# A change to a kernel

A Trainium2 kernel in Tile. Each change is traced through the code before it is run; then its result is given, and at the end why.

## The inputs

From the reference program:

~~~python
kernel_name = 'mk_gnn_ffn_d4_gnn_r8_af9ec4'
~~~

The reference program's inputs, by name, type and shape:

~~~text
x: float32 [384, 512]
src: int32 [6144]
dst: int32 [6144]
L0_gnn_Wv: float32 [512, 512]
L0_gnn_bv: float32 [512]
L0_gnn_Ww: float32 [1024, 1024]
L0_gnn_bw: float32 [1024]
L0_gnn_Wa: float32 [128, 1]
L0_gnn_ba: float32 [1]
L0_gnn_gamma: float32 [512]
L0_gnn_beta: float32 [512]
L1_gnn_W0: float32 [512, 512]
L1_gnn_b0: float32 [512]
L1_gnn_W1: float32 [512, 512]
L1_gnn_b1: float32 [512]
L1_gnn_W2: float32 [512, 512]
L1_gnn_b2: float32 [512]
L1_gnn_gn_weight: float32 [512]
L1_gnn_gn_bias: float32 [512]
L1_gnn_gn_mean_scale: float32 [512]
L1_ffn_w_up: float32 [256, 512]
L1_ffn_w_down: float32 [512, 256]
L2_gnn_W: float32 [512, 512]
L2_gnn_b: float32 [512]
L2_ffn_w_gating: float32 [512, 6]
L2_ffn_gamma: float32 [512]
L2_ffn_w1: float32 [6, 512, 256]
L2_ffn_w2: float32 [6, 256, 512]
L3_gnn_W_self: float32 [512, 512]
L3_gnn_W_neigh: float32 [512, 512]
L3_gnn_bias: float32 [512]
L3_gnn_gamma: float32 [512]
L3_gnn_beta: float32 [512]
L3_ffn_gate_w: float32 [64, 512]
L3_ffn_gate_b: float32 [64]
L3_ffn_w1: float32 [64, 512, 256]
L3_ffn_w3: float32 [64, 512, 256]
L3_ffn_w2: float32 [64, 256, 512]
~~~

## The kernel

This version passes the check below. Parts that the changes do not touch are left out, as marked.

~~~python
from contextlib import ExitStack
import concourse.bass as bass
import concourse.tile as tile
from concourse import mybir
from concourse._compat import with_exitstack
from concourse.ap import dram_disjoint_views
F32 = mybir.dt.float32
F16 = mybir.dt.float16
BF16 = mybir.dt.bfloat16
I32 = mybir.dt.int32
AF = mybir.ActivationFunctionType
OP = mybir.AluOpType
AX = mybir.AxisListType
P = 128
N = 384
NT = N // P
D = 512
KC = D // P
E = 6144
EC = E // P
H0 = 8
HD0 = D // H0
# ... lines 23 to 26 left out
NEG = -1.0e30
W_BUFS = 7
MORE = 4
PLACED = 3
STATIC = 7
SINGLES = 14
HALF = P // 2
FAR = 1.0e6
AHEAD = 4
GQ_BUFS = 8
FETCH = 7
LAG = 2
FILL = D
DIRECT = 2
BLOCKS = [(r,) for r in range(STATIC)]
_twos = [(r, r + 1) for r in range(SINGLES, 64, 2)]
for _r in range(STATIC, SINGLES):
    BLOCKS += _twos[:3] + [(_r,)]
    _twos = _twos[3:]
BLOCKS += _twos
GROUPS = [[(r,) for r in c] for c in (range(4), range(4, STATIC), range(STATIC, 11), range(11, SINGLES))]
_twos = [(r, r + 1) for r in range(SINGLES, 64, 2)]
GROUPS += [_twos[i:i + 5] for i in range(0, len(_twos), 5)]
class WeightStream:
    def __init__(self, loads, slots):
        self.loads, self.slots = loads, slots
        self.tiles, self.taken = [], 0
    def load(self, n=1):
        for _ in range(n):
            self.tiles.append(self.loads[len(self.tiles)]())
    def take(self, n=1, ahead=True):
        first, self.taken = self.taken, self.taken + n
        if ahead:
            self.load(max(0, min(len(self.loads), first + self.slots) - len(self.tiles)))
# ... lines 61 to 68 stand in the diff
                self.last = getattr(self.engine, name)(*args, **kwargs)
            return self.last
        return call
@with_exitstack
def gnn_ffn_kernel(ctx: ExitStack, tc: tile.TileContext, a, out: bass.AP):
    nc = tc.nc
    V, S, G, T = nc.vector, nc.scalar, nc.gpsimd, nc.tensor
    const = ctx.enter_context(tc.tile_pool(name="const", bufs=1))
    wpool = ctx.enter_context(tc.tile_pool(name="weights", bufs=W_BUFS))
    layers = ExitStack()
    act = layers.enter_context(tc.tile_pool(name="act", bufs=2, side="right"))
    rows = layers.enter_context(tc.tile_pool(name="rows", bufs=3, side="right"))
    sm = ctx.enter_context(tc.tile_pool(name="small", bufs=3))
    dram = ctx.enter_context(tc.tile_pool(name="dram", bufs=1, space=bass.MemoryType.DRAM))
    ps = ctx.enter_context(tc.tile_pool(name="ps", bufs=3, space=bass.MemoryType.PSUM))
    pt = ctx.enter_context(tc.tile_pool(name="pt", bufs=2, space=bass.MemoryType.PSUM))
    flip = [0]
    def evacuate(dst, src):
        flip[0] ^= 1
        if flip[0]:
            V.tensor_copy(dst, src)
        else:
            S.copy(dst, src)
    x = const.tile([P, NT, D], F32, name="x")
    for t in range(NT):
        (nc.scalar if t == 1 else nc.sync).dma_start(x[:, t, :], a["x"][t * P:(t + 1) * P, :])
    srci = const.tile([P, EC], I32, name="srci")
    dsti = const.tile([P, EC], I32, name="dsti")
    nc.scalar.dma_start(dsti, a["dst"].rearrange("(p c) -> p c", c=EC))
    nc.scalar.dma_start(srci, a["src"].rearrange("(p c) -> p c", c=EC))
    def load_kn(src, k, n, queue=nc.sync):
        def load():
            w = wpool.tile([P, 4 * D], F32, name="w8")
            v = w.rearrange("p (k n) -> p k n", k=k)
            queue.dma_start(v, src.rearrange("(k p) n -> p k n", p=P))
# ... lines 104 to 107 left out
            w = wpool.tile([P, 4 * D], F32, name="w8")
# ... lines 109 to 121 left out
    def load_expert(j, r):
        def load():
            with tc.issue_after(issued[-1].ins) if issued else ExitStack():
                e = r if r < STATIC else expert_of(order[0], r)
                own = j % (W_BUFS + MORE) < W_BUFS
                w = (wpool if own else more[0]).tile([P, 2, KC, 2 * P], F32, name="w8")
                for i, n in enumerate(("L3_ffn_w1", "L3_ffn_w3")):
                    last = nc.sync.dma_start(w[:, i], a[n][bass.ds(e, 1)].rearrange("o (p k) n -> p (o k) n", p=P))
                got = [w, None]
                second.append((own, e, got))
                while len(second) > (2 if j < E3 - 1 else 0):
                    own, e, to = second.pop(0)
                    to[1] = (late if own else more)[0].tile([P, 2, D], F32, name="w4")
                    last = nc.sync.dma_start(to[1], a["L3_ffn_w2"][bass.ds(e, 1)].rearrange("o (p k) n -> p (o k) n", p=P))
# ... lines 136 to 140 left out
    stream = WeightStream(
# ... lines 142 to 155 left out
    jp = const.tile([P, P], I32, name="jp")
    G.iota(jp, pattern=[[1, P]], base=0, channel_multiplier=-1)
    ident = const.tile([P, P], F32, name="ident")
    known = V.tensor_scalar(ident, jp, 0.0, None, op0=OP.is_equal)
    identb = const.tile([P, P], BF16, name="identb")
    V.tensor_scalar(identb, jp, 0.0, None, op0=OP.is_equal)
    before = const.tile([P, P], F32, name="before")
    V.tensor_scalar(before, jp, 0.0, None, op0=OP.is_lt)
    nodes = const.tile([P, N], F32, name="nodes")
    G.iota(nodes, pattern=[[1, N]], base=0, channel_multiplier=0, allow_small_or_imprecise_dtypes=True)
    down16 = const.tile([P, 16], F32, name="down16")
    G.iota(down16, pattern=[[-1, 16]], base=16, channel_multiplier=0, allow_small_or_imprecise_dtypes=True)
    up16 = const.tile([P, 16], F32, name="up16")
    G.iota(up16, pattern=[[1, 16]], base=0, channel_multiplier=0, allow_small_or_imprecise_dtypes=True)
    first8 = const.tile([P, 8, 8], F32, name="first8")
    G.iota(first8, pattern=[[-1, 8], [1, 8]], base=0, channel_multiplier=0, allow_small_or_imprecise_dtypes=True)
    V.tensor_scalar(first8, first8, 0.0, None, op0=OP.is_lt)
    trib = const.tile([P, P], BF16, name="trib")
    V.tensor_scalar(trib, jp, 0.0, None, op0=OP.is_gt)
    slots = const.tile([P, P], F32, name="slots")
    G.iota(slots, pattern=[[1, P]], base=1, channel_multiplier=0, allow_small_or_imprecise_dtypes=True)
    lane = const.tile([P, 1], F32, name="lane")
    G.iota(lane, pattern=[[0, 1]], base=1, channel_multiplier=1, allow_small_or_imprecise_dtypes=True)
    onesb = const.tile([P, P], BF16, name="onesb")
    V.memset(onesb, 1.0)
    ones = const.tile([P, P], F32, name="ones")
    V.memset(ones, 1.0)
    first_row = const.tile([64, 64], F32, name="first_row")
    V.tensor_scalar(first_row, nodes[:64, :64], -1.0, float(STATIC), op0=OP.mult, op1=OP.add)
    V.tensor_scalar(first_row, first_row, 0.0, 1000.0, op0=OP.max, op1=OP.mult)
    first_col = const.tile([64, 1], F32, name="first_col")
    V.tensor_scalar(first_col, lane[:64, :], -1.0, float(STATIC + 1), op0=OP.mult, op1=OP.add)
    V.tensor_scalar(first_col, first_col, 0.0, 1000.0, op0=OP.max, op1=OP.mult)
    eid = const.tile([64, 1], F32, name="eid")
# ... lines 190 to 195 stand in the diff
        return rooted
    def normalized(src, dst):
        st = sm.tile([P, 6], F32, name="st")
        mv = sm.tile([P, 2], F32, name="mv")
        rs = sm.tile([P, 1], F32, name="rs")
        V.bn_stats(st, src)
        V.bn_aggr(mv, st)
        rsqrt(rs, mv[:, 1:2], bias=eps)
        if dst is None:
            return mv[:, 0:1], rs
        return V.tensor_scalar(dst, src, mv[:, 0:1], rs, op0=OP.subtract, op1=OP.mult)
    def turn(src, xT, t, kc=KC, dt=F32):
        p = pt.tile([P, kc, P], dt, name="tp")
        for k in range(kc):
            T.transpose(p[:, k, :], src[:, k * P:(k + 1) * P], ident if dt == F32 else identb)
        return S.copy(xT[:, :, t * P:(t + 1) * P], p)
    def features(name="xT", kc=KC, dt=F32, pool=act, **kw):
        return pool.tile([P, kc, N], dt, name=name, **kw)
    def rows_tile():
        return act.tile([P, NT, D], F32, name="xn")
    def project(p, xT, t, w, kc=KC, start=True, stop=True):
        for k in range(kc):
            last = T.matmul(p, lhsT=xT[:, k, t * P:(t + 1) * P], rhs=w(k), start=start and k == 0,
                            stop=stop and k == kc - 1)
        return last
    def bc(v, shape, axis):
        return v.unsqueeze(axis).to_broadcast(shape)
    xn, xT = rows_tile(), features()
    with tc.issue_after(known.ins):
        for t in range(NT):
            normed = normalized(x[:, t, :], xn[:, t, :])
            started = turn(xn[:, t, :], xT, t)
    res = xn
    graph = layers.enter_context(tc.tile_pool(name="graph", bufs=1, side="right"))
    AT = graph.tile([P, NT, N], F32, name="AT")
# ... lines 231 to 233 left out
    mats = [dram.tile([N * N, H0], F32, name=f"mat{i}") for i in range(2)]
    attention = ExitStack()
    att = attention.enter_context(tc.tile_pool(name="att", bufs=1))
    vals = att.tile([P, NT, D], F32, name="vals")
    plin = att.tile([P, NT, H0], F32, name="plin")
    with ExitStack() as s1:
# ... lines 240 to 250 left out
        behind = ExitStack()
# ... lines 252 to 256 left out
        V.scalar_tensor_tensor(kidx, srcf, float(N), dstf, op0=OP.mult, op1=OP.add)
# ... lines 258 to 261 left out
        V.tensor_scalar(wa_lin, wa, 0.01, None, op0=OP.mult)
        wa_relu = one.tile([P, 2 * HD0], F32, name="wa_relu")
        V.tensor_scalar(wa_relu, wa, 0.99, None, op0=OP.mult)
# ... lines 265 to 268 left out
        heads = [P, H0, 2 * HD0]
# ... lines 270 to 276 left out
        hot = {}
# ... lines 278 to 288 left out
                pT = pt.tile([P, NT, P], BF16, name="tp")
# ... lines 290 to 294 left out
        for t in range(NT):
            sb = ep.tile([P, EL], F32, name="gq", bufs=GQ_BUFS)
            for cs in halves:
                p = ps.tile([P, D], F32, name="mm")
                shown = project(p, xT, t, lambda k: ww[k // 2][:, k % 2, cs])
# ... lines 300 to 304 left out
        for t in range(NT):
            with tc.issue_after(shown.ins), tc.issue_after(ended.ins):
                sb = ep.tile([P, EW], F32, name="gp", bufs=5)
                pp = wpool.tile([P, 4 * D], F32, name="w8")[:, :3 * D].bitcast(BF16).rearrange(
                    "p (i n) -> p i n", i=3)
                for h, cs in enumerate(halves):
                    p = ps.tile([P, D], F32, name="mm")
                    shown = project(p, xT, t, lambda k: ww[2 + k // 2][:, k % 2, cs])
# ... lines 313 to 325 left out
        with tc.tile_pool(name="pa", bufs=1, space=bass.MemoryType.PSUM) as pa:
            pc = [pa.tile([P, N], F32, name=f"pc{t}") for t in range(NT)]
# ... lines 328 to 342 left out
            sums, counts = {}, []
            def scatter(c):
                return G.indirect_dma_start(out=mats[c % 2],
                                     out_offset=bass.IndirectOffsetOnAxis(ap=kidx[:, c:c + 1], axis=0),
                                     in_=sums.pop(c), in_offset=None)
# ... lines 348 to 352 left out
                    z = [ps.tile([P, D], F32, name="mm") for h in range(2)]
# ... lines 354 to 373 left out
            for c in range(EC):
                behind = ExitStack()
# ... lines 376 to 386 left out
                if c + 1 < EC:
                    multi[c + 1] = multiplied(c + 1)
                    marks.append(counts[-1])
                gp, gq = fetched.pop(c)
                z = multi.pop(c)
                lin = ep.tile([P, H0], F32, name="lin8")
                V.tensor_copy(lin, gq[:, EW:])
                w8 = sums[c] = ep.tile([P, H0], F32, name="w8", bufs=6)
                wide = bc(wa_relu, [P, H0, 2 * HD0], 1)
                if z is None:
                    V.tensor_add(gp, gp, gq[:, :EW])
                    g3 = gp.rearrange("p (h k) -> p h k", h=H0)
                    done = V.scalar_tensor_tensor(g3, g3, 0.0, wide, op0=OP.max, op1=OP.mult)
                else:
                    relu = ep.tile([P, EW], F32, name="relu", bufs=2)
                    g3 = relu.rearrange("p (h k) -> p h k", h=H0)
                    HH = H0 // 2
                    for h in range(2):
                        c8 = slice(h * HH, (h + 1) * HH)
                        done = V.scalar_tensor_tensor(g3[:, c8, :], z[h].rearrange("p (h k) -> p h k", h=HH), 0.0,
                                                      wide[:, c8, :], op0=OP.max, op1=OP.mult)
                for h in range(by_scalar(c)):
                    j = ep.tile([P, 2 * HD0], F32, name="junk", bufs=2)
                    summed = S.activation(j, g3[:, h, :], AF.Identity, accum_out=w8[:, h:h + 1])
                marks.append(summed)
                with tc.issue_after(done.ins):
                    while later:
                        done = later.pop(0)()
                marks.append(done)
                added.append(g3[:, by_scalar(c):, :])
                later.append(lambda c=c, lin=lin: add_linear(c, lin))
                behind.close()
                if c in (4, 12, 20, 28):
                    with tc.issue_after(summed.ins):
                        stream.load()
                        if c == 4:
# ... lines 423 to 616 stand in the diff
    with tc.issue_after(started.ins):
        nc.scalar.dma_start(cols, a["L1_gnn_cols"])
    quant = ExitStack()
    qp = quant.enter_context(tc.tile_pool(name="quant", bufs=2))
    wq = qp.tile([P, 4 * D], BF16, name="wq", bufs=1)
    def ternary():
        w = stream.take()
        p = ps2.tile([P, 2], F32, name="acc")
        T.matmul(p, lhsT=ones, rhs=wscale, start=True, stop=True)
        V.tensor_scalar(wscale, p, 1.0 / (2 * D * P), 1e-5, op0=OP.mult, op1=OP.max)
        winv = sm.tile([P, 2], F32, name="winv")
        V.reciprocal(winv, wscale)
        for i in range(4):
            c = slice(i * D, (i + 1) * D)
            r = qp.tile([P, D], F32, name="rnd")
            V.tensor_scalar(r, w[:, c], winv[:, i // 2:i // 2 + 1], 1.0, op0=OP.mult, op1=OP.min)
# ... lines 633 to 639 stand in the diff
            pw = [ps.tile([P, D], F32, name="mm") for t in range(NT)]
            for k in range(KC):
                for t in range(NT):
# ... lines 643 to 649 stand in the diff
            p = ps2.tile([P, N], F32, name="acc")
            for s in range(NT):
                T.matmul(p, lhsT=xw[:, s, f * P:(f + 1) * P], rhs=SN[:, s, :], start=s == 0, stop=s == NT - 1)
            mean = sm.tile([P, 1], F32, name="mean")
            var = sm.tile([P, 1], F32, name="var")
            S.activation(hT[:, f, :], p, AF.Relu, bias=cols[:, i, f:f + 1], accum_out=mean)
            V.tensor_scalar(mean, mean, cols[:, 5, f:f + 1], 1.0 / N, op0=OP.mult, op1=OP.mult)
            V.tensor_scalar(hT[:, f, :], hT[:, f, :], mean, None, op0=OP.subtract)
            j = qp.tile([P, N], F32, name="sq")
            S.activation(j, hT[:, f, :], AF.Square, accum_out=var)
            rsqrt(var, var, bias=eps, scale=1.0 / N)
            V.tensor_mul(var, var, cols[:, 3, f:f + 1])
            V.tensor_scalar(hT[:, f, :], hT[:, f, :], var, cols[:, 4, f:f + 1], op0=OP.mult, op1=OP.add)
# ... lines 663 to 668 stand in the diff
    upq = wq[:, :2 * D].rearrange("p (k n) -> p k n", k=KC)
    downq = wq[:, 2 * D:].rearrange("p (k n) -> p k n", k=2)
    F1 = 2 * P
    less = const.tile([P, 1], F32, name="less")
    V.memset(less, -MAGIC)
    def quantized(src, q, i):
        big = sm.tile([P, 1], F32, name="big", bufs=6)
        V.tensor_reduce(big, src, AX.X, OP.max, apply_absolute_value=True)
        V.tensor_scalar(big, big, 1e-5, None, op0=OP.max)
        scale = sm.tile([P, 1], F32, name="scale")
        V.reciprocal(scale, big)
        V.tensor_scalar(scale, scale, 127.0, None, op0=OP.mult)
        r = qp.tile(list(src.shape), F32, name="rnd")
        V.tensor_scalar(r, src, scale, MAGIC, op0=OP.mult, op1=OP.add)
        S.activation(q, r, AF.Identity, bias=less)
        V.tensor_scalar(big, big, wscale[:, i:i + 1], 1.0 / 127.0, op0=OP.mult, op1=OP.mult)
        return big
    qT, q1T = features("qT", KC, BF16, qp), features("q1T", 2, BF16, qp)
    xn = rows_tile()
    qs, scales = [], []
    for t in range(NT):
        V.tensor_add(x[:, t, :], x[:, t, :], back[t])
        normalized(x[:, t, :], xn[:, t, :])
        qs.append(qp.tile([P, D], BF16, name="q", bufs=3))
        scales.append(quantized(xn[:, t, :], qs[t], 0))
    ups = []
    for t in range(NT):
        turn(qs[t], qT, t, KC, BF16)
        ups.append(ps2.tile([P, F1], F32, name="acc"))
        project(ups[t], qT, t, lambda k: upq[:, k, :])
    for t in range(NT):
        h1 = qp.tile([P, F1], F32, name="h1")
        V.tensor_scalar(h1, ups[t], scales[t], 127.0, op0=OP.mult, op1=OP.min)
        V.tensor_scalar(h1, h1, 0.0, MAGIC, op0=OP.max, op1=OP.add)
        V.tensor_scalar(h1, h1, MAGIC, None, op0=OP.subtract)
        qs[t] = qp.tile([P, F1], BF16, name="q1", bufs=3)
        scales[t] = quantized(h1, qs[t], 1)
    xn, xT = rows_tile(), features()
    for t in range(NT):
        turn(qs[t], q1T, t, 2, BF16)
        p = ps2.tile([P, D], F32, name="acc")
# ... lines 710 to 716 left out
    scaled = ExitStack()
# ... lines 718 to 723 left out
        p = ps.tile([P, D], F32, name="mm")
# ... lines 725 to 727 left out
    with tc.issue_after(shown.ins):
        gamma = row("L2_ffn_gamma")
    xn, xg = rows_tile(), rows_tile()
    for t in range(NT):
        p = ps2.tile([P, D], F32, name="acc")
# ... lines 733 to 735 left out
        S.activation(r, p, AF.Relu, scale=dis[:, t:t + 1])
# ... lines 737 to 740 left out
    moe = ctx.enter_context(tc.tile_pool(name="moe", bufs=2))
    def experts(xT, load, count, func, weights, weight):
        def hidden(e):
            gate, value, w2 = load()
# ... lines 745 to 747 left out
                p = ps.tile([P, N], F32, name="mm")
# ... lines 749 to 752 left out
                    p = ps.tile([P, N], F32, name="mm")
# ... lines 754 to 759 left out
                p = ps2.tile([P, D], F32, name="acc")
# ... lines 761 to 763 left out
        with tc.tile_pool(name="hidden", bufs=3) as hp:
            waiting = [hidden(0)]
            weights()
            for e in range(1, count):
                waiting.append(hidden(e))
                if e > 1:
                    output(e - 2, *waiting.pop(0))
            for e in (count - 2, count - 1):
                output(e, *waiting.pop(0))
# ... lines 773 to 779 left out
    xT = features()
# ... lines 781 to 791 left out
        p = ps2.tile([E2, N], F32, name="acc")
# ... lines 793 to 796 left out
        p = pt.tile([P, NT, E2], F32, name="tp")
# ... lines 798 to 807 left out
        V.tensor_tensor(comb, pr, bc(g1, sh6, 2), op=OP.is_equal)
        V.tensor_mul(comb, comb, bc(down16[:, :E2], sh6, 1))
        V.tensor_reduce(g2, comb, AX.X, OP.max)
        V.tensor_tensor(comb, comb, bc(g2, sh6, 2), op=OP.is_equal)
# ... lines 812 to 825 left out
    gamma, beta = row("L3_gnn_gamma"), row("L3_gnn_beta")
    b = row("L3_gnn_bias")
    xn, xT = rows_tile(), features()
# ... lines 829 to 833 left out
        p = ps.tile([P, D], F32, name="mm")
# ... lines 835 to 839 left out
    for t in range(NT):
        p = ps2.tile([P, D], F32, name="acc")
# ... lines 842 to 846 left out
        mean, rs = normalized(h, None)
        V.scalar_tensor_tensor(h, h, mean, gamma, op0=OP.subtract, op1=OP.mult)
# ... lines 849 to 852 left out
    xT = gT
# ... lines 854 to 862 left out
        p = ps.tile([P, E3], F32, name="mm")
# ... lines 864 to 882 left out
        V.tensor_scalar(rank, rank, 3.5, None, op0=OP.is_lt)
# ... lines 884 to 892 left out
    plain = T, V, S, G
    T, V, S, G = (InTurn(tc, engine) for engine in plain)
    layers.close()
    more.append(ctx.enter_context(tc.tile_pool(name="more", bufs=MORE, side="right", reuse_waits="tile")))
    stream.slots += MORE
    s3 = ExitStack()
    ex = s3.enter_context(tc.tile_pool(name="experts", bufs=2))
    pickb = moe.tile([P, NT, E3], BF16, name="pickb", bufs=1)
    V.tensor_copy(pickb, pick)
    prow = ps2.tile([E3, E3], F32, name="acc")
    for t in range(NT):
        T.matmul(prow, lhsT=onesb[:, :E3], rhs=pickb[:, t, :], start=t == 0, stop=t == NT - 1)
    pcol = ps2.tile([E3, 1], F32, name="acc")
    for t in range(NT):
        T.matmul(pcol, lhsT=pickb[:, t, :], rhs=onesb[:, 0:1], start=t == 0, stop=t == NT - 1)
    p = ps.tile([P, NT, E3], F32, name="mm")
    T.matmul(p, lhsT=trib, rhs=pickb, start=True, stop=False)
# ... lines 910 to 916 left out
    ahead = moe.tile([E3, E3], F32, name="ahead", bufs=1)
    V.scalar_tensor_tensor(ahead, crow, ccol, before[:E3, :E3], op0=OP.is_equal, op1=OP.mult)
    rankcol = moe.tile([E3, 1], F32, name="rankcol", bufs=1)
    V.scalar_tensor_tensor(ahead, crow, ccol, ahead, op0=OP.is_gt, op1=OP.add, accum_out=rankcol)
# ... lines 921 to 923 left out
    V.scalar_tensor_tensor(place0, p, 1.0, pick, op0=OP.add, op1=OP.mult)
    ordi = moe.tile([1, E3], I32, name="ordi", bufs=1)
    p = ps2.tile([1, E3], F32, name="acc")
    T.matmul(p, lhsT=eid, rhs=perm, start=True, stop=True)
# ... lines 928 to 934 left out
        p = pt.tile([P, KC, P], F32, name="tp")
# ... lines 936 to 951 left out
    for src in (place0, pick):
        p = (pt if src is place0 else ps).tile([E3, N], F32, name="tp" if src is place0 else "mm")
# ... lines 954 to 957 left out
    left = moe.tile([P, NT, E3], F32, name="left", bufs=1)
# ... lines 959 to 976 left out
    def choose(g):
        chosen[g] = []
        for b in GROUPS[g]:
# ... lines 980 to 984 left out
            else:
                src = place0 if b[0] < STATIC else place
# ... lines 987 to 990 left out
        p = ps.tile([P, len(blocks), 2, 6], F32, name="mm")
# ... lines 992 to 996 left out
    def table(g, p):
# ... lines 998 to 1004 left out
        src = ex.tile([P, n], I32, name=f"src{g}", bufs=1)
        dst = ex.tile([P, n], I32, name=f"dst{g}", bufs=1)
# ... lines 1007 to 1012 left out
        V.tensor_scalar(none, num, 0.0, FAR, op0=OP.is_equal, op1=OP.mult)
        V.scalar_tensor_tensor(node, num, -1.0, none, op0=OP.add, op1=OP.add)
        V.tensor_copy(src, node)
        V.scalar_tensor_tensor(none, num, 8.0, none, op0=OP.mult, op1=OP.add)
# ... lines 1017 to 1020 left out
        G.indirect_dma_start(out=rows_of[i % AHEAD], out_offset=None, in_=xnd,
                             in_offset=bass.IndirectOffsetOnAxis(ap=tables[BLOCKS[i]][0], axis=0),
                             bounds_check=N - 1, oob_is_err=False)
    def turned(i):
        p = pt.tile([P, KC, P], F32, name="tp")
# ... lines 1026 to 1034 left out
        p = ps.tile([P, 2, 2 * P], F32, name="mm")
# ... lines 1036 to 1043 left out
        p = pt.tile([P, 2, P], F32, name="tp")
# ... lines 1045 to 1047 left out
        hT = ex.tile([P, 2, P], F32, name="hT")
# ... lines 1049 to 1053 left out
        p = ps.tile([P, D], F32, name="mm") if direct else ps2.tile([P, D], F32, name="acc")
# ... lines 1055 to 1058 left out
        V.tensor_scalar(ye, p, tables[b][2], None, op0=OP.mult)
        if direct:
            return i, ye
        G.indirect_dma_start(out=shares[i % 4], out_offset=bass.IndirectOffsetOnAxis(ap=tables[b][1], axis=0),
                             in_=ye, in_offset=None, bounds_check=8 * N - 1, oob_is_err=False)
# ... lines 1064 to 1066 left out
            sums.extend(ps2.tile([P, D], F32, name="acc") for t in range(NT))
        to = moe.tile([P, N], F32, name="turn", bufs=2)
        V.tensor_scalar(to, nodes, tables[b][3], None, op0=OP.is_equal)
# ... lines 1070 to 1073 left out
    back = []
    def gathered_back(t):
        pool = more[0] if t == 0 else wpool
        parts_ = [(pool.tile([P, 4, D], F32, name="w8"), 4) for _ in range(2)]
# ... lines 1078 to 1093 left out
        for turn, dst in zip(turns, (place, weight)):
            p = ps.tile([P, NT, E3], F32, name="mm")
# ... lines 1096 to 1100 left out
        V.tensor_scalar(hasb, place, 0.5, None, op0=OP.is_gt)
        p = ps2.tile([P, E3], F32, name="acc")
# ... lines 1103 to 1105 left out
        V.scalar_tensor_tensor(most, p, float(N), limit, op0=OP.add, op1=OP.subtract)
# ... lines 1107 to 1109 left out
        turns.append(moe.tile([E3, N], F32, name="turn", bufs=2))
# ... lines 1111 to 1140 left out
        waiting = i, turned_hidden(hid), ws
# ... lines 1142 to 1166 left out
        others = [r[:, j, :] for r, m in others for j in range(m)]
# ... lines 1168 to 1172 left out
    T, V, S, G = plain
# ... lines 1174 to 1178 left out
        V.tensor_tensor(far, place, bc(limit, [P, NT, E3], 1), op=OP.is_gt)
        V.tensor_mul(far, far, weight)
        for r in range(E3):
            w = wpool.tile([P, 4 * D], F32, name="w8")
# ... lines 1183 to 1193 left out
                p = ps.tile([P, N], F32, name="mm")
# ... lines 1195 to 1197 left out
                p = ps.tile([P, N], F32, name="mm")
# ... lines 1199 to 1202 left out
                p = ps2.tile([P, D], F32, name="acc")
# ... lines 1204 to 1231 left out
~~~

## The check

Each version is built for the chip and then run in the instruction-level simulator with its race detector on. The run must end, and the outputs must be finite and agree with the reference within bounds. A version can fail by a data race, a semaphore race, a deadlock, NaN or inf, wrong values, a read of memory that it has not written, or a refusal by the build. The simulator fills memory that was never written with NaN and refuses most reads of bytes that still belong to an earlier tile. Tile gives a tile its slot at its first write; tiles of one tag take their slots in the order in which the code first writes them, while other ready work may be reordered; a deadlock over slots is found when the kernel is built. The race detector takes semaphore waits and drains, with what follows from them, as order. Queue order serves between TensorE's matmuls and transposes, except in the row-tile case below; on another engine it does not order a compute instruction's write after an earlier compute instruction's read, whatever the distance. It also counts as data races, when nothing orders them, two engines on one PSUM bank and 32-partition quadrant, reads included; two matmuls from different row tiles of one tiling mode into one bank and quadrant; and two Pool instructions in which different Q7 cores both read or both write the same 16 partitions, the cores being counted from each operand's start partition. A wait on an engine's compute instruction covers its earlier compute instructions. Most reads of SBUF or PSUM bytes last written under another tensor's name are refused, padding included.

## Change 1, to the kernel above

~~~diff
--- before.py
+++ after.py
@@ -61,8 +61,8 @@
         got = self.tiles[first:first + n]
         return got if n > 1 else got[0]
 class InTurn:
-    def __init__(self, tc, engine):
-        self.tc, self.engine, self.last = tc, engine, None
+    def __init__(self, tc, engine, last=None):
+        self.tc, self.engine, self.last = tc, engine, last
     def __getattr__(self, name):
         def call(*args, **kwargs):
             with self.tc.issue_after(self.last.ins) if self.last is not None else ExitStack():
@@ -190,6 +190,8 @@
     V.tensor_scalar(eid, lane[:64, :], -1.0, None, op0=OP.add)
     eps = const.tile([P, 1], F32, name="eps")
     V.memset(eps, LN_EPS)
+    less_half = const.tile([P, 1], F32, name="less_half")
+    V.memset(less_half, -0.5)
     def rsqrt(dst, src, bias=0.0, scale=1.0):
         rooted = S.activation(dst, src, AF.Sqrt, bias=bias, scale=scale)
         V.reciprocal(dst, dst)
@@ -423,194 +425,327 @@
                             bv = row("L0_gnn_bv")
             done = later.pop()()
             for c in range(EC - LAG, EC):
-                scatter(c)
-            with tc.issue_after(done.ins):
-                for t in range(NT):
-                    counted = V.tensor_copy(AT[:, t, :], pc[t])
+                scattered = scatter(c)
+            plain = T, V, S, G
+            T, V, S, G = (InTurn(tc, *e) for e in zip(plain, (counts[-1], done, summed, scattered)))
+            wv = stream.take(ahead=False)
+            def valued(t):
+                p = pt.tile([P, D], F32, name="tp")
+                project(p, xT, t, lambda k: wv[:, k, :], stop=False)
+                T.matmul(p, lhsT=ones[0:1, :], rhs=bv[0:1, :], start=False, stop=True)
+                return p
+            pv = [valued(0), valued(1)]
+            dis = graph.tile([P, NT], F32, name="dis")
+            for t in range(NT):
+                S.activation(AT[:, t, :], pc[t], AF.Identity, accum_out=dis[:, t:t + 1])
     ps2 = ctx.enter_context(tc.tile_pool(name="ps2", bufs=3, space=bass.MemoryType.PSUM))
-    up_rows = bc(up16, [P, 2, 16], 1)
-    down_rows = bc(down16, [P, 3, 16], 1)
-    def shifted(x, xn):
-        hot = sm.tile([P, 3, 16], F32, name="hot")
-        V.tensor_scalar(hot, xn[:, 64:112].rearrange("p (f k) -> p f k", f=3), 0.5, None, op0=OP.is_gt)
-        V.tensor_mul(hot, hot, down_rows)
-        top = sm.tile([P, 3], F32, name="top")
-        V.tensor_reduce(top, hot, AX.X, OP.max)
-        some = sm.tile([P, 3], F32, name="some")
-        V.tensor_scalar(some, top, 0.5, None, op0=OP.is_gt)
-        V.tensor_scalar(top, top, -1.0, 16.0, op0=OP.mult, op1=OP.add)
-        V.tensor_mul(top, top, some)
-        ints = sm.tile([P, 2], I32, name="ints")
-        V.scalar_tensor_tensor(ints[:, 0:1], top[:, 1:2], 16.0, top[:, 0:1], op0=OP.mult, op1=OP.add)
-        V.tensor_copy(ints[:, 1:2], top[:, 2:3])
-        sh = sm.tile([P, 2], I32, name="sh")
-        V.tensor_tensor(sh[:, 0:1], ints[:, 0:1], ints[:, 1:2], op=OP.logical_shift_left)
-        V.tensor_scalar(sh[:, 0:1], sh[:, 0:1], 255, None, op0=OP.bitwise_and)
-        V.tensor_tensor(sh[:, 1:2], ints[:, 0:1], ints[:, 1:2], op=OP.logical_shift_right)
-        ops = sm.tile([P, 2], F32, name="ops")
-        V.tensor_scalar(ops, xn[:, 39:41], 0.5, None, op0=OP.is_gt)
-        left = sm.tile([P, 1], F32, name="left1")
-        V.tensor_mul(left, ops[:, 0:1], ops[:, 1:2])
-        V.tensor_sub(ops[:, 1:2], ops[:, 1:2], left)
-        V.tensor_scalar(left, xn[:, 0:1], 0.5, None, op0=OP.is_gt)
-        V.tensor_scalar(ops, ops, left, None, op0=OP.mult)
-        shf = sm.tile([P, 2], F32, name="shf")
-        V.tensor_copy(shf, sh)
-        V.tensor_mul(shf, shf, ops)
-        ires = sm.tile([P, 1], I32, name="ires")
-        V.tensor_add(ires, shf[:, 0:1], shf[:, 1:2])
-        inib = sm.tile([P, 2], I32, name="inib")
-        V.tensor_scalar(inib[:, 0:1], ires, 15, None, op0=OP.bitwise_and)
-        V.tensor_scalar(inib[:, 1:2], ires, 4, None, op0=OP.logical_shift_right)
-        nib = sm.tile([P, 2], F32, name="nib")
-        V.tensor_copy(nib, inib)
-        V.tensor_add(left, ops[:, 0:1], ops[:, 1:2])
-        oh = sm.tile([P, 2, 16], F32, name="oh")
-        V.tensor_tensor(oh, up_rows, bc(nib, [P, 2, 16], 2), op=OP.is_equal)
-        V.tensor_scalar(oh, oh, left, 2.0, op0=OP.mult, op1=OP.mult)
-        c = x[:, 128:160]
-        V.tensor_add(c, c, oh.rearrange("p f k -> p (f k)"))
-    behind = ExitStack()
-    behind.enter_context(tc.issue_after(counted.ins))
+    for t, p in enumerate(pv):
+        S.copy(vals[:, t, :], p)
     p = ps2.tile([P, NT], F32, name="acc")
     for t in range(NT):
         for s in range(NT):
-            turned = T.matmul(p[:, t:t + 1], lhsT=AT[:, s, t * P:(t + 1) * P], rhs=ones[:, 0:1], start=s == 0,
-                              stop=s == NT - 1)
+            T.matmul(p[:, t:t + 1], lhsT=AT[:, s, t * P:(t + 1) * P], rhs=ones[:, 0:1], start=s == 0, stop=s == NT - 1)
+    A1 = graph.tile([P, NT, N], F32, name="A1")
+    SN = graph.tile([P, NT, N], F32, name="SN")
+    rdeg = graph.tile([P, N], F32, name="rdeg")
     dcol = graph.tile([P, NT], F32, name="dcol")
+    rcol = graph.tile([P, NT], F32, name="rcol")
+    for t in range(NT):
+        V.tensor_copy(A1[:, t, :], AT[:, t, :])
+        V.tensor_add(A1[:, t, t * P:(t + 1) * P], A1[:, t, t * P:(t + 1) * P], ident)
+    V.tensor_scalar(dis, dis, 1.0, None, op0=OP.add)
     V.tensor_scalar(dcol, p, 1.0, None, op0=OP.add)
-    rcol = graph.tile([P, NT], F32, name="rcol")
     V.tensor_scalar(rcol, p, 1.0, None, op0=OP.max)
     V.reciprocal(rcol, rcol)
-    A1 = graph.tile([P, NT, N], F32, name="A1")
-    SN = graph.tile([P, NT, N], F32, name="SN")
-    dis = graph.tile([P, NT], F32, name="dis")
-    for t in range(NT):
-        V.tensor_copy(A1[:, t, :], AT[:, t, :])
-        V.tensor_add(A1[:, t, t * P:(t + 1) * P], A1[:, t, t * P:(t + 1) * P], ident)
-    V.tensor_reduce(dis, A1, AX.X, OP.add)
-    rsqrt(dcol, dcol)
-    rooted = rsqrt(dis, dis)
-    wv = stream.take(ahead=False)
-    def valued(t):
-        p = pt.tile([P, D], F32, name="tp")
-        project(p, xT, t, lambda k: wv[:, k, :], stop=False)
-        last = T.matmul(p, lhsT=ones[0:1, :], rhs=bv[0:1, :], start=False, stop=True)
-        return last, S.copy(vals[:, t, :], p)
-    def along(col):
+    S.activation(dcol, dcol, AF.Sqrt)
+    S.activation(dis, dis, AF.Sqrt)
+    V.reciprocal(dcol, dcol)
+    V.reciprocal(dis, dis)
+    def along(col, dst):
         p = ps2.tile([P, N], F32, name="acc")
         for t in range(NT):
-            last = T.matmul(p[:, t * P:(t + 1) * P], lhsT=col[:, t:t + 1].to_broadcast([P, P]), rhs=ident, start=True,
-                            stop=True)
-        return p, last
-    with tc.issue_after(turned.ins), tc.issue_after(rooted.ins):
-        first, _ = valued(0)
-    with tc.issue_after(first.ins):
-        dinv, _ = along(dcol)
-        rdeg, last = along(rcol)
-    with tc.issue_after(last.ins):
-        for t in (1, 2):
-            _, copied = valued(t)
-    for t in range(NT):
-        V.scalar_tensor_tensor(SN[:, t, :], A1[:, t, :], dcol[:, t:t + 1], dinv, op0=OP.mult, op1=OP.mult)
-    for t in range(NT):
-        V.tensor_mul(AT[:, t, :], AT[:, t, :], rdeg)
-    behind.close()
+            T.matmul(p[:, t * P:(t + 1) * P], lhsT=col[:, t:t + 1].to_broadcast([P, P]), rhs=ident, start=True,
+                     stop=True)
+        S.copy(dst, p)
     hT = features()
     wscale = sm.tile([P, 2], F32, name="wscale", bufs=1)
     with ExitStack() as s2:
         mp = s2.enter_context(tc.tile_pool(name="mp", bufs=1))
         with tc.issue_after(summed.ins):
             gamma, beta = row("L0_gnn_gamma"), row("L0_gnn_beta")
-        with tc.issue_after(counted.ins):
-            for t in range(NT):
-                V.tensor_add(x[:, t, :], x[:, t, :], beta)
+        spare = act.tile([P, NT, D], F32, name="y", bufs=1)
+        dinv = spare[:, 2, :N]
+        along(dcol, dinv)
+        along(rcol, rdeg)
+        S.copy(vals[:, 2, :], valued(2))
+        wtern = stream.tiles[stream.taken + 1]
+        junk = spare[:, 0:2, :].rearrange("p a d -> p (a d)")
+        for i in range(2):
+            S.activation(junk, wtern[:, i * 2 * D:(i + 1) * 2 * D], AF.Abs, accum_out=wscale[:, i:i + 1])
+        for t in range(NT):
+            V.tensor_add(x[:, t, :], x[:, t, :], beta)
+        for t in range(NT):
+            V.tensor_mul(SN[:, t, :], A1[:, t, :], dinv)
         J = N // 2
         PAIRS = H0 // 2
-        read, turned_y = [], []
-        def scored(t):
-            m = mp.tile([P, H0, N], F32, name="m", bufs=2)
-            for half in range(2):
-                c = slice(half * J, (half + 1) * J)
-                m0, m1 = (mp.tile([P, J, H0], F32, name=f"m{i}", bufs=2) for i in range(2))
-                for v, mat in zip((m0, m1), mats):
-                    loaded = nc.sync.dma_start(v, mat[t * P * N:(t + 1) * P * N, :].rearrange("(p j) h -> p j h", j=N)[:, c, :])
-                V.tensor_max(m[:, :, c].rearrange("p h j -> p j h"), m0, m1)
-            mx = sm.tile([P, H0], F32, name="mx")
-            V.tensor_reduce(mx, m, AX.X, OP.max)
-            V.tensor_scalar(mx, mx, NEG / 10, None, op0=OP.max)
-            V.tensor_add(mx, mx, plin[:, t, :])
-            V.tensor_sub(mx, plin[:, t, :], mx)
-            den = sm.tile([P, H0], F32, name="den")
-            read.append(loaded)
-            def exped(h):
-                S.activation(m[:, h, :], m[:, h, :], AF.Exp, bias=mx[:, h:h + 1], accum_out=den[:, h:h + 1])
-            py = ps2.tile([P, PAIRS, P], F32, name="acc")
-            exped(0)
-            exped(1)
+        cut = [slice(half * J, (half + 1) * J) for half in range(2)]
+        m, others, es = {}, {}, {}
+        mx2 = [mp.tile([P, 2, H0], F32, name="mx2", bufs=3) for t in range(NT)]
+        mx = [mp.tile([P, H0], F32, name="mx", bufs=3) for t in range(NT)]
+        den = [mp.tile([P, H0], F32, name="den", bufs=3) for t in range(NT)]
+        read = []
+        def loaded(t, half):
+            if half == 0:
+                m[t] = mp.tile([P, N, H0], F32, name="m", bufs=3)
+            others[t, half] = mp.tile([P, J, H0], F32, name="m1", bufs=2)
+            for v, mat in zip((m[t][:, cut[half], :], others[t, half]), mats):
+                read.append(nc.sync.dma_start(
+                    v, mat[t * P * N:(t + 1) * P * N, :].rearrange("(p j) h -> p j h", j=N)[:, cut[half], :]))
+        def joined(t, half):
+            c = m[t][:, cut[half], :]
+            V.tensor_tensor(c, c, others.pop((t, half)), op=OP.max)
+            V.tensor_reduce(mx2[t][:, half, :], c.rearrange("p j h -> p h j"), AX.X, OP.max)
+        def offset(t):
+            V.scalar_tensor_tensor(mx[t], mx2[t][:, 0, :], NEG / 10, mx2[t][:, 1, :], op0=OP.max, op1=OP.max)
+            V.tensor_add(mx[t], mx[t], plin[:, t, :])
+            V.tensor_sub(mx[t], plin[:, t, :], mx[t])
+        def exped(t, h):
+            e = es[t, h] = mp.tile([P, N], F32, name="e", bufs=4)
+            S.activation(e, m[t][:, :, h], AF.Exp, bias=mx[t][:, h:h + 1], accum_out=den[t][:, h:h + 1])
+        ets = {}
+        def turned_scores(t, i):
+            for h in (2 * i, 2 * i + 1):
+                p = pt.tile([P, NT, P], F32, name="tp") if i % 2 else ps.tile([P, NT, P], F32, name="mm")
+                e = es.pop((t, h))
+                for j in range(NT):
+                    T.transpose(p[:, j, :], e[:, j * P:(j + 1) * P], ident)
+                ets[t, h] = p
+        def copied(t, i):
+            for h in (2 * i, 2 * i + 1):
+                et = mp.tile([P, NT, P], F32, name="et", bufs=4)
+                S.copy(et, ets[t, h])
+                ets[t, h] = et
+        def times_values(t, i):
+            if i == 0:
+                summed_[t] = ps2.tile([P, PAIRS, P], F32, name="acc")
+            for j in range(NT):
+                for o in range(2):
+                    h = 2 * i + o
+                    T.matmul(summed_[t][o * HD0:(o + 1) * HD0, i, :], lhsT=vals[:, j, h * HD0:(h + 1) * HD0],
+                             rhs=ets[t, h][:, j, :], start=j == 0, stop=j == NT - 1)
+        def heads(t):
+            for h in range(4):
+                exped(t, h)
+                if h == 1:
+                    turned_scores(t, 0)
+                    yield
+            turned_scores(t, 1)
+            yield
             for i in range(PAIRS):
-                ets = []
-                for h in (2 * i, 2 * i + 1):
-                    p = pt.tile([P, NT, P], F32, name="tp")
-                    for j in range(NT):
-                        T.transpose(p[:, j, :], m[:, h, j * P:(j + 1) * P], ident)
-                    et = mp.tile([P, NT, P], F32, name="et", bufs=4)
-                    if h + 2 < H0:
-                        exped(h + 2)
-                    S.copy(et, p)
-                    ets.append(et)
-                for j in range(NT):
-                    for o, et in enumerate(ets):
-                        h = 2 * i + o
-                        T.matmul(py[o * HD0:(o + 1) * HD0, i, :], lhsT=vals[:, j, h * HD0:(h + 1) * HD0],
-                                 rhs=et[:, j, :], start=j == 0, stop=j == NT - 1)
-            yT = mp.tile([P, PAIRS, P], F32, name="yT")
-            turned_y.append(S.copy(yT, py))
+                copied(t, i)
+                if i + 2 < PAIRS:
+                    exped(t, 2 * i + 4)
+                    exped(t, 2 * i + 5)
+                times_values(t, i)
+                if i + 2 < PAIRS:
+                    turned_scores(t, i + 2)
+                yield
+        summed_ = {}
+        def turned_back(t):
             p = ps.tile([P, D], F32, name="mm")
             for i in range(PAIRS):
-                T.transpose(p[:, i * P:(i + 1) * P], yT[:, i, :], ident)
-            V.tensor_scalar(den, den, 1e-30, None, op0=OP.max)
-            V.reciprocal(den, den)
-            return p, den
-        wtern = stream.tiles[stream.taken + 1]
-        with tc.issue_after(copied.ins):
-            for i in range(2):
-                weighed = S.activation(mp.tile([P, 2 * D], F32, name="abs"), wtern[:, i * 2 * D:(i + 1) * 2 * D], AF.Abs,
-                             accum_out=wscale[:, i:i + 1])
-        def finished(t, py, den):
-            y = mp.tile([P, D], F32, name="yt")
-            V.tensor_mul(y.rearrange("p (h d) -> p h d", h=H0),
-                         py.rearrange("p (h d) -> p h d", h=H0), bc(den, [P, H0, HD0], 2))
-            lo = mp.tile([P, D], F32, name="lo")
-            S.activation(lo, y, AF.Relu, scale=-1.0)
+                T.transpose(p[:, i * P:(i + 1) * P], yTs[t][:, i, :], ident)
+            yield
+            y = ys[t] = mp.tile([P, D], F32, name="yt", bufs=2)
+            V.tensor_scalar(den[t], den[t], 1e-30, None, op0=OP.max)
+            V.reciprocal(den[t], den[t])
+            V.tensor_mul(y.rearrange("p (h d) -> p h d", h=H0), p.rearrange("p (h d) -> p h d", h=H0),
+                         bc(den[t], [P, H0, HD0], 2))
+        ys, los = {}, {}
+        def elu(t):
+            lo = los[t] = mp.tile([P, D], F32, name="lo", bufs=2)
+            S.activation(lo, ys[t], AF.Relu, scale=-1.0)
             S.activation(lo, lo, AF.Exp, scale=-1.0)
+        def stats(src):
+            st = mp.tile([P, 6], F32, name="st1", bufs=6)
+            mv = mp.tile([P, 2], F32, name="mv1", bufs=6)
+            V.bn_stats(st, src)
+            V.bn_aggr(mv, st)
+            return mv
+        def rooted(mv):
+            rs = mp.tile([P, 1], F32, name="rs1", bufs=6)
+            G.tensor_tensor(rs, mv[:, 1:2], eps, op=OP.add)
+            G.tensor_tensor(rs, rs, less_half, op=OP.pow)
+            return rs
+        def residual(t):
+            y = ys[t]
             V.scalar_tensor_tensor(y, y, 0.0, res[:, t, :], op0=OP.max, op1=OP.add)
-            V.scalar_tensor_tensor(y, lo, -1.0, y, op0=OP.add, op1=OP.add)
-            mean, rs = normalized(y, None)
-            V.scalar_tensor_tensor(y, y, mean, gamma, op0=OP.subtract, op1=OP.mult)
+            yield
+            V.scalar_tensor_tensor(y, los[t], -1.0, y, op0=OP.add, op1=OP.add)
+            yield
+            mvs[t] = stats(y)
+        mvs = {}
+        def scaled(t, rs):
+            y = ys[t]
+            V.scalar_tensor_tensor(y, y, mvs[t][:, 0:1], gamma, op0=OP.subtract, op1=OP.mult)
+            yield
             V.scalar_tensor_tensor(x[:, t, :], y, rs, x[:, t, :], op0=OP.mult, op1=OP.add)
-            normalized(x[:, t, :], lo)
-            V.tensor_add(x[:, t, :], x[:, t, :], lo)
-            shifted(x[:, t, :], lo)
-            xn = mp.tile([P, D], F32, name="xnt")
-            normalized(x[:, t, :], xn)
-            return xn
+            yield
+            mvs[t] = stats(x[:, t, :])
+        def normed(t, rs, lo):
+            mean = mvs[t][:, 0:1]
+            V.tensor_scalar(lo, x[:, t, 0:112], mean, rs, op0=OP.subtract, op1=OP.mult)
+            off = mp.tile([P, 2], F32, name="off", bufs=3)
+            V.scalar_tensor_tensor(off[:, 0:1], mean, -1.0, rs, op0=OP.mult, op1=OP.mult)
+            V.tensor_scalar(off[:, 1:2], rs, 1.0, None, op0=OP.add)
+            S.activation(x[:, t, :], x[:, t, :], AF.Identity, bias=off[:, 0:1], scale=off[:, 1:2])
+        def shifted(t0, n, xn):
+            hot = mp.tile([P, 3 * n, 16], F32, name=f"hot{n}", bufs=1)
+            V.tensor_scalar(hot.rearrange("p (g f) k -> p g (f k)", g=n), xn[:, :, 64:112], 0.5, None, op0=OP.is_gt)
+            ops = mp.tile([P, n, 2], F32, name=f"ops{n}", bufs=1)
+            V.tensor_scalar(ops, xn[:, :, 39:41], 0.5, None, op0=OP.is_gt)
+            V.tensor_mul(hot, hot, bc(down16, [P, 3 * n, 16], 1))
+            V.tensor_tensor(ops[:, :, 1:2], ops[:, :, 1:2], ops[:, :, 0:1], op=OP.is_gt)
+            yield
+            top = mp.tile([P, 3 * n], F32, name=f"top{n}", bufs=1)
+            V.tensor_reduce(top, hot, AX.X, OP.max)
+            mark = mp.tile([P, n, 1], F32, name=f"mark{n}", bufs=1)
+            V.tensor_scalar(mark, xn[:, :, 0:1], 0.5, None, op0=OP.is_gt)
+            ints = mp.tile([P, n, 3], I32, name=f"ints{n}", bufs=1)
+            V.tensor_scalar(ints.rearrange("p g f -> p (g f)"), top, -1.0, 16.0, op0=OP.mult, op1=OP.add)
+            V.tensor_mul(ops, ops, mark.to_broadcast([P, n, 2]))
+            V.tensor_scalar(ints, ints, 15, None, op0=OP.bitwise_and)
+            yield
+            V.tensor_add(mark, ops[:, :, 0:1], ops[:, :, 1:2])
+            value = mp.tile([P, n, 1], I32, name=f"value{n}", bufs=1)
+            V.scalar_tensor_tensor(value, ints[:, :, 1:2], 16.0, ints[:, :, 0:1], op0=OP.mult, op1=OP.add)
+            sh = mp.tile([P, n, 2], I32, name=f"sh{n}", bufs=1)
+            V.tensor_tensor(sh[:, :, 0:1], value, ints[:, :, 2:3], op=OP.logical_shift_left)
+            V.tensor_tensor(sh[:, :, 1:2], value, ints[:, :, 2:3], op=OP.logical_shift_right)
+            V.tensor_scalar(sh[:, :, 0:1], sh[:, :, 0:1], 255, None, op0=OP.bitwise_and)
+            yield
+            shf = mp.tile([P, n, 2], F32, name=f"shf{n}", bufs=1)
+            V.tensor_mul(shf, sh, ops)
+            ires = mp.tile([P, n, 1], I32, name=f"ires{n}", bufs=1)
+            V.tensor_add(ires, shf[:, :, 0:1], shf[:, :, 1:2])
+            inib = mp.tile([P, 2 * n], I32, name=f"inib{n}", bufs=1)
+            nibs = inib.rearrange("p (g f) -> p g f", f=2)
+            V.tensor_scalar(nibs[:, :, 0:1], ires, 15, None, op0=OP.bitwise_and)
+            V.tensor_scalar(nibs[:, :, 1:2], ires, 4, None, op0=OP.logical_shift_right)
+            yield
+            oh = mp.tile([P, 2 * n, 16], F32, name=f"oh{n}", bufs=1)
+            V.tensor_tensor(oh, bc(up16, [P, 2 * n, 16], 1), bc(inib, [P, 2 * n, 16], 2), op=OP.is_equal)
+            o = oh.rearrange("p (g f) k -> p g (f k)", g=n)
+            V.scalar_tensor_tensor(o, o, 2.0, mark.to_broadcast([P, n, 32]), op0=OP.mult, op1=OP.mult)
+            c = x[:, t0:t0 + n, 128:160]
+            V.tensor_add(c, c, o)
         pw0 = []
-        def begun(t, xn):
-            turn(xn, hT, t)
+        xw0 = act.tile([P, NT, D], F32, name="y", bufs=1)
+        def begun(t, mv, rs):
+            xn = mp.tile([P, D], F32, name="lo", bufs=2)
+            V.tensor_scalar(xn, x[:, t, :], mv[:, 0:1], rs, op0=OP.subtract, op1=OP.mult)
+            p = ps2.tile([P, KC, P], F32, name="acc")
+            for k in range(KC):
+                T.transpose(p[:, k, :], xn[:, k * P:(k + 1) * P], ident)
+            S.copy(hT[:, :, t * P:(t + 1) * P], p)
             p = ps.tile([P, D], F32, name="mm")
             project(p, hT, t, lambda k: w0[:, k, :])
             pw0.append(p)
-        with tc.issue_after(weighed.ins):
-            soft = [scored(0), scored(1)]
-        xn0 = finished(0, *soft[0])
-        soft.append(scored(2))
-        shown = turned_y[-1]
+        def begun_kept(t):
+            if t == 1:
+                S.activation(xw0[:, t, :], pw0[t], AF.Identity, scale=dcol[:, t:t + 1])
+            else:
+                V.tensor_scalar(xw0[:, t, :], pw0[t], dcol[:, t:t + 1], None, op0=OP.mult)
+        def every(g):
+            for _ in g:
+                pass
+        def at(t):
+            S.copy(yT_(t), summed_[t])
+            back = turned_back(t)
+            yield
+            every(back)
+            yield
+            elu(t)
+            yield
+            every(residual(t))
+            rs = rooted(mvs[t])
+            yield
+            every(scaled(t, rs))
+            rs = rooted(mvs[t])
+            yield
+            ls = mp.tile([P, 1, 112], F32, name="ls", bufs=2)
+            normed(t, rs, ls[:, 0, :])
+            yield
+            every(shifted(t, 1, ls))
+            mv = stats(x[:, t, :])
+            rs = rooted(mv)
+            yield
+            begun(t, mv, rs)
+            yield
+            begun_kept(t)
+            yield
+        def steps(g, n=1):
+            for _ in range(n):
+                next(g)
+        yTs = {}
+        def yT_(t):
+            yTs[t] = mp.tile([P, PAIRS, P], F32, name="yT")
+            return yTs[t]
+        for half in range(2):
+            loaded(0, half)
+        for t in range(NT):
+            for half in range(2):
+                joined(t, half)
+                if t + 1 < NT:
+                    loaded(t + 1, half)
+            offset(t)
         with tc.issue_after(read[-1].ins):
             w0 = stream.take()
-        begun(0, xn0)
-        for t in (1, 2):
-            begun(t, finished(t, *soft[t]))
+        every(heads(0))
+        hd1, at0 = heads(1), at(0)
+        steps(hd1)
+        steps(at0)
+        steps(hd1)
+        steps(at0)
+        steps(hd1)
+        steps(at0)
+        steps(hd1)
+        steps(at0)
+        every(hd1)
+        hd2, at1 = heads(2), at(1)
+        steps(hd2)
+        steps(at1)
+        steps(hd2)
+        steps(at0)
+        steps(at1)
+        steps(at0)
+        steps(hd2)
+        steps(at1)
+        steps(at0)
+        steps(hd2)
+        steps(at1)
+        steps(at0)
+        steps(at1)
+        steps(hd2)
+        steps(at1)
+        steps(hd2)
+        shown = S.last
+        at2 = at(2)
+        steps(at2)
+        steps(at1)
+        steps(at2)
+        steps(at0)
+        steps(at2)
+        steps(at1)
+        steps(at2)
+        steps(at2)
+        steps(at1)
+        steps(at2)
+        steps(at2)
+        steps(at2)
+        steps(at2)
+        counted = V.last
+        T, V, S, G = plain
     attention.close()
     late.append(ctx.enter_context(tc.tile_pool(name="late", bufs=7)))
     cols = const.tile([P, 6, KC], F32, name="cols")
@@ -633,7 +768,7 @@
             V.tensor_scalar(r, r, -1.0, MAGIC, op0=OP.max, op1=OP.add)
             V.tensor_scalar(wq[:, c], r, MAGIC, None, op0=OP.subtract)
     for i in range(3):
-        xw = act.tile([P, NT, D], F32, name="y", bufs=1)
+        xw = act.tile([P, NT, D], F32, name="y", bufs=1) if i > 0 else xw0
         pw = pw0
         if i > 0:
             w = stream.take()
@@ -643,7 +778,10 @@
                     T.matmul(pw[t], lhsT=hT[:, k, t * P:(t + 1) * P], rhs=w[:, k, :], start=k == 0,
                              stop=k == KC - 1)
         for t in range(NT):
-            evacuate(xw[:, t, :], pw[t])
+            if i > 0 and t == 1:
+                S.activation(xw[:, t, :], pw[t], AF.Identity, scale=dcol[:, t:t + 1])
+            elif i > 0:
+                V.tensor_scalar(xw[:, t, :], pw[t], dcol[:, t:t + 1], None, op0=OP.mult)
         hT = features()
         back = [ps.tile([P, D], F32, name="mm") for t in range(NT)] if i == 2 else None
         for f in range(KC):
@@ -663,6 +801,8 @@
         if i == 0:
             with tc.issue_after(counted.ins):
                 ternary()
+                for t in range(NT):
+                    V.tensor_mul(AT[:, t, :], AT[:, t, :], rdeg)
     for f in range(KC):
         for t in range(NT):
             T.transpose(back[t][:, f * P:(f + 1) * P], hT[:, f, t * P:(t + 1) * P], ident)
~~~

### Trace

**Step 1. The hunks.**
- `InTurn.__init__` gains `last`, so a wrapper can start behind a given instruction.
- `less_half`, const [P,1], is memset to -0.5.
- The large hunk wraps the four engines from the end of the edge loop. `wv` and two `valued` tiles (tag `tp`) move before the close of `pa`, and ScalarE writes `AT` with row sums into `dis`. `SN` loses its row factor `dcol`. `spare` and `xw0` take act tag `y`. The softmax and finishing work become generators over `mm`, `tp`, `acc` and new `mp` tags. The rsqrt moves to Pool.
- In the layer-1 loop, `xw` is `xw0` for i = 0 and is scaled by `dcol` for i > 0.
- The `AT` times `rdeg` multiply moves behind `ternary()`.

**Step 2. Wrappers.** Do the names resolve? `T, V, S, G` are locals of the kernel, so closures such as `turn` and `project` see the wrappers. `S.last` and `V.last` are plain instance attributes, so `__getattr__` is not entered. `scatter` returns the Pool DMA, `summed` is an `S.activation`, and `done` orders VectorE already. The append to `counts` is left out, but `marks.append(counts[-1])` shows it holds instructions. Each of the four wrapped engines now issues the calls made through its wrapper strictly in traced order, so a slot wait is safe if everything that releases it is traced earlier.

**Step 3. PSUM at the `pa` close.** `ps` 3, `pt` 2 and `pa` 3 make 8 banks. `valued(0)` and `valued(1)` fill `tp`. `S.copy(vals[:, t, :], p)` frees both before `valued(2)`. `ps2` takes the banks of `pc` after the `AT` activations. Degree, `dinv` and `rdeg` use three `acc` slots, all read before `summed_[0]` is written.

**Step 4. Degrees.** `dis` is the row sum of `AT` plus 1, which equals the old reduce over `A1` with its diagonal. `dcol` is the column sum plus 1. Square root on ScalarE and reciprocal on VectorE follow for both. The V reciprocals wait on S roots, which wait on V additions already traced, so no cycle forms.

**Step 5. Is `dcol` applied exactly once?** `SN[s, n] = A1[s, n] * dinv[n]`, and `xw` row s carries `dcol[:, s]`. For i = 0 `begun_kept` applies it, and the loop skips evacuation when i is 0. For i = 1, 2 tile t = 1 goes to ScalarE and the others to VectorE, each once. The product `lhsT=xw, rhs=SN` is unchanged. Whether the omitted later layers read `SN` cannot be seen.

**Step 6. Tag `y`, one slot.** `spare` holds `dinv` in row 2 and `junk` in rows 0 and 1, disjoint. The last reader of `dinv` is the `SN` multiply. `xw0` is first written by `begun_kept(0)`, much later on V. `wtern` is read on S after `valued(2)` was traced, so even a load waiting on the slot of `wv` is released.

**Step 7. Score loads.** `m` has 3 slots for three t. `m1` has 2: loads (0,0) and (0,1) fill them, and load (1,0) follows `joined(0,0)`, which reads the first. The middle trip is alike, and the last issues no loads. `cut` covers 0:192 and 192:384, so `m[t]` is completely written. `mx2` halves combine as max(max(a, NEG/10), b), and the offset remains plin − (max + plin).

**Step 8. `heads(t)`.** It yields six times. Pair 0 puts two tiles in `mm`, pair 1 two in `tp`. `copied(0)` frees the `mm` pair before pair 2 needs it, and `copied(1)` frees `tp` before pair 3. `e` has 4 slots: h = 4 needs h = 0, whose transposes are traced. `et` has 4: pair 2 needs pair 0, read by `times_values(t, 0)`. In `summed_[t]`, each i completes all j before the next start flag. The two o halves sit in different quadrants, so no open group loses its bits. K is 128, so there is no second row tile.

**Step 9. Step counts.** `at(t)` yields nine times. `hd1` gets 4 steps, then `every`. `hd2` gets exactly 6. `at0` gets 4, then steps 5 to 8, then one, making 9. `at1` gets 6 and then 3. `at2` gets 9. No `next` raises StopIteration.

**Step 10. `mm` across the interleave.** During `hd1` two are held, and `at0` step 2 takes the third and V frees it. `hd2` step 3 writes pair 2 into two slots. `at0` step 8 then needs one for `pw0[0]`: the `at1` step 2 tile was read by `V.tensor_mul`, so the third is free. `hd2` step 5 frees pair 2. `at2` step 2 takes a tile beside `pw0[0]`, and `at0` step 9 frees the latter. `pw0[1]` comes at `at1` step 8 with two slots free. `pw0[2]` is likewise clear. In `acc`, `summed_[0]` and `summed_[1]` are copied before the transposes of `begun(0)` need a slot beside `summed_[2]`.

**Step 11. Small SBUF tags.** `yT` has one slot. The second copy at `at1` step 1 follows the transposes of `at0` step 2, the third follows `at1` step 2. `lo` has two, in order lo0, lo1, xn0, lo2, xn1, xn2: xn0 needs lo0, read in `at0` step 4, and lo2 needs lo1, read in `at1` step 4. The third `yt` needs `ys[0]`, finished at `at0` step 5. Allocation 7 of `mv1` needs number 1, 8 needs 2, and 9 needs 3, read by `begun(0)`. All are traced earlier.

**Step 12. Arithmetic of the finish.** `normed` gives x(1+rs) − mean·rs, equal to x plus its norm. `ls` is read from `x` before that overwrite. In `shifted`, a missing one-hot gives 16 & 15 = 0, as `some` did. `is_gt(ops1, ops0)` equals ops1 minus the product. `mark` is rewritten only after its reader. The shifts use int32, and `hot1` is [P,3,16] against 48 columns. These match the old values.

**Step 13. Pool.** `rooted` computes (var+eps)^-0.5 on [P,1] SBUF operands starting at partition 0, so each core touches only its own partitions. `eps` and `less_half` are written by memset. The Trainium skill does not say whether pow is accepted on Pool, and no printed line excludes it.

**Step 14. Space.** New `mp` is about 36864 + 12288 + 6144 + 6144 + 2048 + 4096 + 4096 bytes plus about 2.5 KiB, near 74 KB against about 67.6 KB. `rdeg` adds 1536. Visible const, weights, act, graph, att and rows come to about 129 KB, so roughly 203 KB of the about 208 KiB (212,992 bytes) that the Trainium skill's SBUF page gives. Omitted tags prevent a closed total.

**Step 15. Moved `AT` multiply.** `rdeg` is a graph tile written by `S.copy(dst, p)`. The printed layer-1 loop reads only `SN`, and `A1` was copied before the multiply. Tile tracks the later readers.

**Step 16. Weighing.** No fault was found. The riskiest new access is the `mm` tile for `pw0[0]` under strict engine order, closed by `V.tensor_mul(y.rearrange(...), p.rearrange(...), ...)` of `at1` step 2. Residual risk lies in SBUF space, pow on Pool, and unseen readers of `SN` or of removed names. The forecast is that it passes.

Verdict before the run: it passes the check (chance of passing: 80 in 100).

### Result

The version passed the check. It also gave the right result on a Trainium2 chip.

## Why change 1 passed

A near version deadlocked:

~~~text
DeadlockException: Deadlock detected!
Tile w8_3515 (needed by I-3516, InstDMACopy from kernel.py::111) is waiting for a slot of tag 'w8' (without tag= or offset=, a tile's tag is its name) of pool 'weights' (bufs=7); all of that tag's slots are held by w8_1116, w8_1505, w8_1896, w8_2879, w8_2881, w8_2883, w8_2886.
Tile tp_3252 (needed by I-3253, InstMatmult from kernel.py::69) is waiting for a slot of tag 'tp' (without tag= or offset=, a tile's tag is its name) of pool 'pt' (bufs=2); all of that tag's slots are held by tp_3233, tp_3237.
If the tiles on a line above must be live at the same time, raise bufs= for their tag or give some of them another tag.
[cut]
~~~

From that version to this one:

~~~diff
--- before.py
+++ after.py
@@ -645,5 +645,8 @@
             xn = mp.tile([P, D], F32, name="lo", bufs=2)
             V.tensor_scalar(xn, x[:, t, :], mv[:, 0:1], rs, op0=OP.subtract, op1=OP.mult)
-            turn(xn, hT, t)
+            p = ps2.tile([P, KC, P], F32, name="acc")
+            for k in range(KC):
+                T.transpose(p[:, k, :], xn[:, k * P:(k + 1) * P], ident)
+            S.copy(hT[:, :, t * P:(t + 1) * P], p)
             p = ps.tile([P, D], F32, name="mm")
             project(p, hT, t, lambda k: w0[:, k, :])
@@ -689,18 +692,15 @@
             yTs[t] = mp.tile([P, PAIRS, P], F32, name="yT")
             return yTs[t]
+        for half in range(2):
+            loaded(0, half)
         for t in range(NT):
             for half in range(2):
-                loaded(t, half)
-                if t == 0:
-                    joined(0, half)
-            if t == 0:
-                offset(0)
+                joined(t, half)
+                if t + 1 < NT:
+                    loaded(t + 1, half)
+            offset(t)
         with tc.issue_after(read[-1].ins):
             w0 = stream.take()
         every(heads(0))
-        for t in (1, 2):
-            for half in range(2):
-                joined(t, half)
-            offset(t)
         hd1, at0 = heads(1), at(0)
         steps(hd1)
~~~

The easiest place to break was the PSUM slot for the transposes of `begun(0)`. They run in `at0` step 8, between `hd2` steps 4 and 5. `hd2` step 4 ends with `turned_scores(2, 3)`. Pair 3 is odd, so its two tiles fill both `tp` slots until `copied(2, 3)` in `hd2` step 6.

The near version called `turn(xn, hT, t)` there, which takes a third `tp` tile. `InTurn` holds ScalarE to traced order, so `copied(2, 3)` cannot pass the copy inside `turn`, and that copy waits for the blocked transposes. The message shows this: `tp_3252` waits while `tp_3233` and `tp_3237` hold `pt` (bufs=2). That these two are pair 3 is likely, since the message does not name their lines. The waiting `w8_3515` is likely a consequence, because `w0` stays held until `project` in `begun`.

`p = ps2.tile([P, KC, P], F32, name="acc")` removes the cycle. Of three `acc` slots only `summed_[2]` is live there, as `summed_[0]` and `summed_[1]` were copied in step 1 of `at0` and `at1`. The reordered loads touch no `tp` tile. Either hunk alone was not run. The deciding rule, a slot wait closed into a cycle by forced engine order, comes from the code and the message.

The trace in hindsight. The forecast was right. Step 10 decided it: it gives the transposes of `begun(0)` an `acc` slot beside `summed_[2]`. Steps 8 and 10 never said that pair 3 holds both `tp` slots at that moment, so the reason for avoiding `tp` stayed unnamed.

Step 10 is false in "`pw0[1]` comes at `at1` step 8 with two slots free". By then `at2` step 2 has read its own tile and `at0` step 9 has read `pw0[0]`, so all three `mm` slots are free.

Step 14 rested on left-out tags, step 13 left pow on Pool open, and step 5 left later readers of `SN` unseen. The build, the simulator pass and the correct chip result settle these for this kernel.

To carry over. When generators are interleaved under forced per-engine order, list for each resumed step the PSUM tiles that the other generators hold, and check that every slot a new tile needs is released by an instruction traced earlier.
